# Segment sum of the hidden layer split over both partition halves of a PSUM bank, with the node degree counted in a separate matmul and carried on partition 96

A Trainium2 kernel in raw Bass, reviewed for correctness before it was run.

## The reference

~~~python
import numpy as np
import jax
import jax.numpy as jnp
def _softmax(x, axis=-1):
    return jax.nn.softmax(x, axis=axis)
def _gelu(x):
    return jax.nn.gelu(x, approximate=True)
def _silu(x):
    return jax.nn.silu(x)
def _sigmoid(x):
    return jax.nn.sigmoid(x)
def _layernorm(x, axis=-1, eps=1e-05):
    m = jnp.mean(x, axis=axis, keepdims=True)
    v = jnp.var(x, axis=axis, keepdims=True)
    return (x - m) / jnp.sqrt(v + eps)
def _scatter_add(tgt, idx, src, axis=0):
    return tgt.at[idx].add(src)
def _segment_sum(src, seg, n):
    return jax.ops.segment_sum(src, seg, n)
kernel_name = 'mk_gnn_preln_d2_gnn_r8_89a80f'
def setup_inputs(seed: int=0):
    np.random.seed(seed)
    _w = jnp.asarray
    def _rec_inputs():
        import jax
        import jax.numpy as jnp
        _gk = jax.random.key(seed)
        x = -0.0005121 + 1.001 * jax.random.normal(jax.random.fold_in(_gk, 1), (6250, 64), jnp.float32)
        _s = jax.random.randint(jax.random.fold_in(_gk, 2), (100000,), 0, 6250, jnp.int32)
        _d = jax.random.randint(jax.random.fold_in(_gk, 3), (100000,), 0, 6250, jnp.int32)
        _loop = jnp.arange(6250, dtype=jnp.int32)
        src = jnp.concatenate([_s, _d, _loop])
        dst = jnp.concatenate([_d, _s, _loop])
        _o = jnp.argsort(dst, stable=True)
        src = src[_o]
        dst = dst[_o]
        edge_attr_64 = 0.000189758 + 1.00013 * jax.random.normal(jax.random.fold_in(_gk, 11), (206250, 64), jnp.float32)
        edge_weight = jax.random.uniform(jax.random.fold_in(_gk, 13), (206250,), jnp.float32, 0.0, 0.999998)
        return (x, src, dst, edge_attr_64, edge_weight)
    x, src, dst, edge_attr_64, edge_weight = _rec_inputs()
    def _L0_gnn_setup():
        import jax, jax.numpy as jnp
        import numpy as np
        N, E = (6250, 100000)
        NODE_D, EDGE_D, HID = (64, 64, 64)
        key = jax.random.key(seed)
        ks = jax.random.split(key, 12)
        node_features = jax.random.normal(ks[0], (N, NODE_D), dtype=jnp.float32)
        edge_index = jax.random.randint(ks[1], (2, E), 0, N, dtype=jnp.int64)
        edge_features = jax.random.normal(ks[2], (E, EDGE_D), dtype=jnp.float32)
        s = 0.05
        W1 = jax.random.normal(ks[3], (NODE_D + EDGE_D, HID), dtype=jnp.float32) * s
        b1 = jax.random.normal(ks[4], (HID,), dtype=jnp.float32) * s
        W2 = jax.random.normal(ks[5], (HID, HID), dtype=jnp.float32) * s
        b2 = jax.random.normal(ks[6], (HID,), dtype=jnp.float32) * s
        U1 = jax.random.normal(ks[7], (NODE_D + HID, HID), dtype=jnp.float32) * s
        c1 = jax.random.normal(ks[8], (HID,), dtype=jnp.float32) * s
        U2 = jax.random.normal(ks[9], (HID, NODE_D), dtype=jnp.float32) * s
        c2 = jax.random.normal(ks[10], (NODE_D,), dtype=jnp.float32) * s
        return {'node_features': node_features, 'edge_index': edge_index, 'edge_features': edge_features, 'W1': W1, 'b1': b1, 'W2': W2, 'b2': b2, 'U1': U1, 'c1': c1, 'U2': U2, 'c2': c2}
    _L0_gnn_all = _L0_gnn_setup()
    _L0_gnn_in = {k: v for k, v in _L0_gnn_all.items() if k in ('W1', 'b1', 'W2', 'b2', 'U1', 'c1', 'U2', 'c2')}
    del _L0_gnn_all
    def _L1_gnn_setup():
        import jax, jax.numpy as jnp
        import numpy as np
        N_NODES = 6250
        N_EDGES = 100000
        D_FEAT = 64
        key = jax.random.key(seed)
        k1, k2, k3 = jax.random.split(key, 3)
        x = jax.random.normal(k1, (N_NODES, D_FEAT), dtype=jnp.float32)
        eidx = jax.random.randint(k2, (2, N_EDGES), 0, N_NODES, dtype=jnp.int64)
        enorm = jax.random.uniform(k3, (N_EDGES,), dtype=jnp.float32)
        return {'x': x, 'eidx': eidx, 'enorm': enorm}
    _L1_gnn_all = _L1_gnn_setup()
    _L1_gnn_in = {k: v for k, v in _L1_gnn_all.items() if k in ()}
    del _L1_gnn_all
    return {'x': x, 'src': src, 'dst': dst, 'edge_attr_64': edge_attr_64, 'edge_weight': edge_weight, 'L0_gnn_W1': _L0_gnn_in['W1'], 'L0_gnn_b1': _L0_gnn_in['b1'], 'L0_gnn_W2': _L0_gnn_in['W2'], 'L0_gnn_b2': _L0_gnn_in['b2'], 'L0_gnn_U1': _L0_gnn_in['U1'], 'L0_gnn_c1': _L0_gnn_in['c1'], 'L0_gnn_U2': _L0_gnn_in['U2'], 'L0_gnn_c2': _L0_gnn_in['c2']}
def reference(x, src, dst, edge_attr_64, edge_weight, L0_gnn_W1, L0_gnn_b1, L0_gnn_W2, L0_gnn_b2, L0_gnn_U1, L0_gnn_c1, L0_gnn_U2, L0_gnn_c2):
    import jax
    import jax.numpy as jnp
    def _L0_gnn_ref(node_features, edge_index, edge_features, W1, b1, W2, b2, U1, c1, U2, c2):
        import jax, jax.numpy as jnp
        import numpy as np
        N, E = (6250, 100000)
        NODE_D, EDGE_D, HID = (64, 64, 64)
        src = edge_index[0]
        dst = edge_index[1]
        src_features = node_features[src]
        msg_input = jnp.concatenate([src_features, edge_features], axis=-1)
        h = jax.nn.relu(msg_input @ W1 + b1)
        messages = h @ W2 + b2
        aggregated = jax.ops.segment_sum(messages, dst, num_segments=node_features.shape[0])
        update_input = jnp.concatenate([node_features, aggregated], axis=-1)
        g = jax.nn.relu(update_input @ U1 + c1)
        new_node_features = g @ U2 + c2
        return new_node_features
    def _L1_gnn_ref(x, eidx, enorm):
        import jax, jax.numpy as jnp
        import numpy as np
        N_NODES = 6250
        N_EDGES = 100000
        D_FEAT = 64
        sidx, tidx = (eidx[0], eidx[1])
        message = x[sidx] * enorm[:, None]
        res = jax.ops.segment_sum(message, tidx, num_segments=x.shape[0])
        return res
    edge_index = jnp.stack([src, dst])
    h = jnp.maximum(_layernorm(x, axis=-1), 0.0)
    x = x + _L0_gnn_ref(h, edge_index, edge_attr_64, L0_gnn_W1, L0_gnn_b1, L0_gnn_W2, L0_gnn_b2, L0_gnn_U1, L0_gnn_c1, L0_gnn_U2, L0_gnn_c2)
    h = jnp.maximum(_layernorm(x, axis=-1), 0.0)
    x = x + _L1_gnn_ref(h, edge_index, edge_weight)
    return x
_drawn_inputs = setup_inputs
def setup_inputs(seed=0):
    import zlib
    import numpy as np
    out = dict(_drawn_inputs(seed))
    spreads = {}
    factors = {'edge_attr_64': 3.034, 'L0_gnn_c1': 4.032, 'L0_gnn_b1': 2.75}
    for name, (base, spread) in spreads.items():
        noise = np.random.default_rng([zlib.crc32(name.encode()), seed]).standard_normal(out[name].shape)
        drawn = base * np.exp(spread * noise) if base else spread * noise
        out[name] = jnp.asarray(drawn.astype(out[name].dtype))
    for name, factor in factors.items():
        out[name] = (out[name] * factor).astype(out[name].dtype)
    return out
~~~

## The kernel before

This version passed the check below.

Parts that the change does not touch are left out, as marked.

~~~python
from contextlib import ExitStack
import concourse.bass as bass
from concourse import mybir
ALU = mybir.AluOpType
ACT = mybir.ActivationFunctionType
F32 = mybir.dt.float32
I32 = mybir.dt.int32
BF16 = mybir.dt.bfloat16
F16 = mybir.dt.float16
AX_X = mybir.AxisListType.X
ds = bass.ds
P = 128
D = 64
T = 8
GE = P * T
W = 40
RING = 3
TWO = 2
NP = 125
BLK = 5
CN = NP * BLK
BC = BLK * D
WT = 6
PARTS = 3
FAR = -20000.0
ROUND = 12582912.0
SLACK = 31.0
STAGE = 4
QUAD = 4
LATE = 2
BACK = 4
SPLIT = 3
PIECES = 10
SLOTS = 4
ALONE = 6
def steps(eng, count, unroll, body):
    assert count % unroll == 0
    for slot in range(unroll):
        body(slot, slot)
    with eng.Fori(1, count // unroll) as turn:
        for slot in range(unroll):
            body(turn * unroll + slot, slot)
def piped(eng, count, unroll, stages, between=None, alone=None):
    assert count % unroll == 0
    longest = max(lag for lag, _ in stages)
# ... lines 46 to 57 left out
    for c in range(count, count + longest):
        step(c, c % unroll)
def unrolled(count, stages, at, between):
    for c in range(count + max(lag for lag, _ in stages)):
        if c == at:
            between()
        for lag, body in stages:
            if 0 <= c - lag < count:
                body(c - lag, (c - lag) % 2)
def in_turns(eng, count, unroll, stages, alone):
    longest = max(lag for lag, _ in stages)
    whole = count // unroll
# ... lines 70 to 87 left out
def build(nc, x, src, dst, edge_attr, edge_weight, w1, b1, w2, b2, u1, c1, u2, c2, out):
    N = x.shape[0]
    E = src.shape[0]
    NB = N // NP
    CHUNKS = NB // BLK
    FULL = E // GE
    GROUPS = FULL + 1
    OVERLAP = FULL * GE - (E - GE)
    HALF = (GROUPS // 2 + 1, GROUPS // 2 - 1)
    BATCHES = GROUPS // 2
    TILES = GROUPS * T
    COLS = 2 * T * WT
    GC = T * WT
    ROW = NB * GC
    KEYS = NB * WT
    PARAMETERS = 9
    WINDOWS = -(-N // W)
# ... lines 105 to 107 left out
    SUMMED = [min(GROUPS, -int(-(CN * (c + 1) + SLACK) // per_group) + 1) for c in range(CHUNKS)]
    READY = [SUMMED[c] + 6 for c in range(CHUNKS)]
    QUADS = GROUPS // QUAD
    GAP = 4
# ... lines 112 to 115 left out
    LATE_AT, LATE_STEP, LATE_FRONT = {}, [], []
# ... lines 117 to 132 left out
    LATE_QUAD = [q for s in range(GROUPS) for _, _, q in LATE_AT[s]]
# ... lines 134 to 143 left out
    FIRST_PIECE = [sum(len(pieces(i)) for i in range(b)) for b in range(BATCHES + 1)]
    LAST_BATCH = [(SUMMED[c] - 1) // 2 for c in range(CHUNKS)]
    table1 = nc.dram_tensor("table1", (N, D), F32, kind="Internal").ap()
    table2 = nc.dram_tensor("table2", (N, D), F32, kind="Internal").ap()
    adjacency = nc.dram_tensor("adjacency", (GROUPS, P, ROW), F32, kind="Internal").ap()
    partial = nc.dram_tensor("partial", (P, BATCHES * COLS), F32, kind="Internal").ap()
    QCOLS = QUAD * GC
    CW = BLK * GC
    assert all(multiplied(b) > 0 for b in range(BATCHES))
    with ExitStack() as ctx:
        def sb(name, shape, dt=F32):
            return ctx.enter_context(nc.sbuf_tensor(name, shape, dt))
        def psum(name, shape):
            return ctx.enter_context(nc.psum_tensor(name, shape, F32))
        def sem(name):
            return ctx.enter_context(nc.semaphore(name))
# ... lines 160 to 163 left out
        row_sum = sb("row_sum", [NP, NB])
        mean = sb("mean", [NP, NB])
        var = sb("var", [NP, NB])
        std = sb("std", [NP, NB])
        rstd = sb("rstd", [NP, NB])
        sq = sb("sq", [NP, 2, BC])
        nodes = sb("nodes", [P, 2 * N + W])
        hT = nodes[0:D + 1, 0:N]
        acc1 = nodes[0:D + 1, N:]
        acc2 = nodes[0:D, 0:N + W]
        t_stage = sb("t_stage", [D + 1, 2, CN])
        stage = sb("stage", [P, max(STAGE * ROW, 10 * GE)])
        tiles = stage[:, 0:STAGE * ROW].rearrange("p (s h c) -> p s h c", s=STAGE, h=NB)
        early = stage[:, 0:10 * GE].rearrange("g (k h e) -> g k h e", k=5, h=2)
        wgt_g = early[:, 0]
        dst_i = early[:, 1].bitcast(I32)
        rel_g = early[:, 1]
        src_i = early[:, 2].bitcast(I32)
        hi_g = early[:, 2]
# ... lines 183 to 206 left out
        rings = sb("rings", [P, 3 * TWO * T * D + TWO * T * (D + 1)])
        eaT = rings[:, 0:TWO * T * D].rearrange("p (s a e) -> p s a e", s=TWO, e=P)
        pre = rings[:, TWO * T * D:2 * TWO * T * D].rearrange("p (s t f) -> p s t f", s=TWO, f=D)
        lo_g = rings[:, 0:2 * GE].rearrange("g (h e) -> g h e", h=2)
        ea_ring = rings[:, 2 * TWO * T * D:3 * TWO * T * D].rearrange("p (s f) -> p s f", s=TWO)
        hid = rings[:, 3 * TWO * T * D:].rearrange("p (s t f) -> p s t f", s=TWO, f=D + 1)
        rows = sb("rows", [P, RING, T, D])
        hot = sb("hot", [P, TWO, T, W])
        h_stage = hot[0:NP, :, :, :].rearrange("p s t w -> p (s t w)").rearrange("p (s f) -> p s f", s=2)
        key_now = sb("key_now", [P, T])
        QW = 2 * P
        KW = 2 * KEYS
        bld = sb("bld", [P, 2 * (QW + PARTS * QW + KW)])
        bld_bf = bld[:, :].bitcast(BF16)
        assert 2 * GROUPS * T <= 2 * (QW + PARTS * QW + KW) and PIECES * 4 * BLK * GC <= STAGE * ROW
        def quad(at, n):
            return bld_bf[:, 2 * at:2 * at + 4 * n].rearrange("p (e t) -> p e t", t=4)
        hot_eq = [quad(s * QW, P) for s in range(2)]
        hot_w = [[quad(2 * QW + s * (PARTS * QW + KW) + k * QW, P) for k in range(PARTS)] for s in range(2)]
# ... lines 226 to 242 left out
        ident = sb("ident", [P, P])
        ones = sb("ones", [P, P])
        iota = sb("iota", [P, 2 * W])
        eps = sb("eps", [P, 1])
        w1a = sb("w1a", [D + 1, D])
        w1b2 = sb("w1b2", [P, P])
        w2b = sb("w2b", [D + 1, D])
        w2bT = sb("w2bT", [D, D + 1])
        w2u = sb("w2u", [D + 1, D])
        u1a = sb("u1a", [D + 1, D])
        u1b = sb("u1b", [D, D])
        u2_s = sb("u2_s", [D + 1, D])
        twice = sb("twice", [P, D])
        pair = [psum(f"pair{i}", [P, 2, 512]) for i in range(4)]
        ea_bank = pair[0][:, 0, :]
        q_bank = pair[0][:, 1, :]
        sum_bank = pair[1][:, 0, :]
        mid_bank = pair[1][:, 1, :]
        build_bank = [pair[2][:, 0, :], pair[2][:, 1, :], pair[3][:, 0, :]]
# ... lines 262 to 325 left out
        t1_stored = [sem(f"t1_stored{s}") for s in range(2)]
        gathered = [sem(f"gathered{s}") for s in range(RING)]
        ea_loaded = [sem(f"ea_loaded{s}") for s in range(TWO)]
        ea_turned = sem("ea_turned")
        eaT_kept = sem("eaT_kept")
        q_made = sem("q_made")
        pre_made = sem("pre_made")
        hid_made = sem("hid_made")
        hot_made = sem("hot_made")
        acc_added = sem("acc_added")
        group_done = sem("group_done")
        eq_made = sem("eq_made")
        quad_made = sem("quad_made")
        tile_built = sem("tile_built")
        tile_kept = sem("tile_kept")
        adj_stored = [sem(f"adj_stored{s}") for s in range(STAGE)]
        direct_done = sem("direct_done")
        direct_kept = sem("direct_kept")
        late_loaded = [sem(f"late_loaded{s}") for s in range(LATE)]
# ... lines 345 to 398 left out
        def back_loads(n):
            return sum(LATE_FRONT[i] is not None or ready_for(2 * LATE_QUAD[i]) > 0
                       for i in range(n % BACK, n + 1, BACK))
        def half_of(bank, i):
            return bank[i % 2 * D:(i % 2 + 1) * D, :]
        def load_x(eng, c):
            eng.dma_start(by_block(chunked(x_all, c)), blocks(x, c)).then_inc(x_loaded[c], 16)
        def load_groups(eng, tile, dram, loaded):
            split = (HALF[0] - 1) * GE
            for h, g0, n, start in ((0, 1, HALF[0] - 1, 0), (1, 0, HALF[1], split)):
                many = n // 16 * 16
                of = dram[start:start + n * GE].rearrange("(g e) -> g e", e=GE)
                eng.dma_start(tile[g0:g0 + many, h, :], of[0:many, :]).then_inc(loaded, 16)
                eng.dma_start(tile[g0 + many:g0 + n, h, :], of[many:n, :]).then_inc(loaded, 16)
            eng.dma_start(tile[0:1, 0, :], dram[E - GE:E].rearrange("(o e) -> o e", o=1)).then_inc(loaded, 16)
        block = ctx.enter_context(nc.Block())
# ... lines 415 to 524 left out
            for s in range(2):
                sp.wait_ge(t1_stored[s], 16 * CHUNKS // 2)
                sp.wait_ge(out_stored[s], 16 * CHUNKS // 2)
        @block.gpsimd
        def _(pool):
            pool.memset(eps[:, :], 1e-5).then_inc(consts_set, 1)
            pool.memset(ones[:, :], 1.0).then_inc(consts_set, 1)
            pool.memset(ident[:, :], 0.0).then_inc(pool_step, 1)
            pool.memset(w1b2[:, :], 0.0).then_inc(pool_step, 1)
            pool.wait_ge(pool_step, 2)
            pool.affine_select(out=ident[:, :], in_=ident[:, :], compare_op=ALU.not_equal, fill=1.0, base=0,
                               pattern=[[-1, P]], channel_multiplier=1).then_inc(consts_set, 1)
            pool.iota(iota[:, :], [[1, 2 * W]], base=0, channel_multiplier=0,
                      allow_small_or_imprecise_dtypes=True).then_inc(consts_set, 1)
            pool.memset(bad[:, :], 0.0).then_inc(consts_set, 1)
            pool.memset(t_stage[:, :, :], 1.0).then_inc(consts_set, 1)
            pool.dma_start(w1a[0:D, :], w1[0:D, :]).then_inc(w1_loaded, 16)
            pool.dma_start(w1a[D:D + 1, :], b1.rearrange("(o f) -> o f", o=1)).then_inc(w1_loaded, 16)
            for to, of in ((w1b2[0:D, 0:D], w1[D:2 * D, :]),
                           (w1b2[D:P, D:P], w1[D:2 * D, :]), (w2b[0:D, :], w2),
                           (w2b[D:D + 1, :], b2.rearrange("(o f) -> o f", o=1)),
                           (u1a[0:D, :], u1[0:D, :]), (u1b[:, :], u1[D:2 * D, :]), (u2_s[0:D, :], u2),
                           (u1a[D:D + 1, :], c1.rearrange("(o f) -> o f", o=1)),
                           (u2_s[D:D + 1, :], c2.rearrange("(o f) -> o f", o=1))):
                pool.dma_start(to, of).then_inc(par_loaded, 16)
            for t in (t_base, t_max, t_min):
                pool.memset(t[:, :, :], 0.0).then_inc(consts_set, 1)
            pool.memset(base[:, :], 0.0).then_inc(consts_set, 1)
            pool.iota(least[:, :], [[HALF[0], 2]], base=-1, channel_multiplier=1,
                      allow_small_or_imprecise_dtypes=True).then_inc(consts_set, 1)
            pool.memset(t_cols[:, :, :], FAR).then_inc(consts_set, 1)
            pool.iota(col_off[:, :, :], [[W, 2], [0, T], [1, WT]], base=0, channel_multiplier=0,
                      allow_small_or_imprecise_dtypes=True).then_inc(consts_set, 1)
            pool.wait_ge(consts_set, 13)
            pool.memset(hT[D:D + 1, :], 1.0).then_inc(ones_set, 1)
            pool.wait_ge(ones_set, 1)
            pool.memset(acc1[:, :], 0.0).then_inc(consts_set, 1)
            pool.memset(hid[:, :, :, D:D + 1], 1.0).then_inc(consts_set, 1)
            pool.iota(iota_key[:, :], [[1, KEYS]], base=0, channel_multiplier=0,
                      allow_small_or_imprecise_dtypes=True).then_inc(iotas_set, 1)
            pool.iota(iota_lo[:, :, :], [[1, P], [0, 4]], base=0, channel_multiplier=0,
                      allow_small_or_imprecise_dtypes=True).then_inc(iotas_set, 1)
            pool.wait_ge(src_loaded, 80)
            for h in range(2):
                n = HALF[h]
                pool.tensor_copy(src_f[0:n, h, :], src_i[0:n, h, :]).then_inc(src_made, 1)
# ... lines 571 to 575 left out
            for h in range(2):
                n = HALF[h]
                pool.wait_ge(hi_made, h + 1)
                pool.tensor_scalar(hi_g[0:n, h, :], hi_g[0:n, h, :], ROUND, None, ALU.add).then_inc(hi_made, 1)
            for h in range(2):
                n = HALF[h]
                pool.wait_ge(hi_made, h + 3)
                pool.tensor_scalar(hi_g[0:n, h, :], hi_g[0:n, h, :], -ROUND, None, ALU.add).then_inc(hi_made, 1)
            def gather(table, g, slot):
                for t in range(T):
# ... lines 586 to 593 left out
            def gather2(g):
                if g >= RING:
                    pool.wait_ge(group_done, GROUPS + g - RING + 1)
                gather(table2, g, g % RING)
            pool.wait_ge(consts_set, 15)
            pool.wait_ge(iotas_set, 2)
            pool.wait_ge(ones_set, 1)
# ... lines 601 to 616 left out
        def _(act):
# ... lines 618 to 630 left out
            load_groups(act, wgt_g, edge_weight, wgt_loaded)
            act.wait_ge(consts_set, 1)
            act.activation(fast_f[0:NP, :], eps[0:NP, :], ACT.Sqrt)
            def stage_hT(c, slot):
# ... lines 635 to 637 left out
            def stage_t1(c, slot):
                wait_step(act, t1_made, c)
                act.copy(chunked(row_all, c), tall(slot)).then_inc(t1_staged, 1)
            def keep(j, to):
                h, q = j // 2 % 2, j % 2
                g0, n = first_of(h), HALF[h]
# ... lines 644 to 670 left out
            def make_hid(g, slot):
                wait_step(act, pre_made, g)
                wait_step(act, group_done, g - TWO)
                act.activation(hid[:, slot, :, 0:D], pre[:, slot, :, :], ACT.Relu).then_inc(hid_made, 1)
            def keep_tile(g, t):
                i = g * T + t
# ... lines 677 to 749 left out
            def stage_a(c, slot):
                wait_step(act, a_turned, c - 2)
                act.copy(t_stage[0:D, slot, :], acc2[:, ds(c * CN, CN)]).then_inc(a_staged, 1)
            def slow_eaT(g, slot):
                keep_eaT(g, slot, pair[slot][:, 0, :])
# ... lines 755 to 770 left out
        def _(pe):
            def hold():
                pe.sem_inc(pe_held, 1)
            pe.wait_ge(consts_set, 6)
            def turn_half(j):
                h, q = j // 2 % 2, j % 2
# ... lines 777 to 796 left out
            def make_t1(c, slot):
# ... lines 798 to 802 left out
                for b in range(BLK):
                    n0 = c * CN + b * NP
                    last = pe.matmul(tall(slot)[:, b * D:(b + 1) * D], hT[:, n0:n0 + NP], w1a[:, :],
                                     start=True, stop=True)
                last.then_inc(t1_made, 1)
            unrolled(CHUNKS, ((0, turn_h), (1, make_t1)), 4, turn_sources)
            for j in range(4, 12):
                pe.wait_ge(kept_act, j - 1)
                if j < 8:
                    pe.wait_ge(lo_made, 1 + (j - 4) // 2)
                else:
                    pe.wait_ge(wgt_loaded, 80)
                turn_half(j)
            pe.wait_ge(kept_act, 12)
            pe.wait_ge(par_loaded, 16 * PARAMETERS)
            pe.transpose(pair[3][0:D, 0, 0:D + 1], w2b[:, :], ident[0:D + 1, 0:D + 1]).then_inc(w2_turned, 1)
            pe.wait_ge(w2_kept, 1)
            pe.matmul(pair[3][0:D + 1, 1, 0:D], w2bT[:, :], u1b[:, :], start=True, stop=True).then_inc(w2u_made, 1)
            pe.wait_ge(w2u_kept, 1)
            pe.wait_ge(bad_made, 3)
            pe.matmul(pair[3][:, 0, 0:2 * T + 2], ones[:, :], bad[:, :], start=True, stop=True).then_inc(bad_summed, 1)
            pe.wait_ge(cols_made, 1)
            pe.wait_ge(t1_staged, CHUNKS)
            for h in range(2):
                n = HALF[h]
                pe.transpose(pair[2][:, h, 0:n], t_cols[0:n, h, :], ident[0:n, 0:n]).then_inc(cols_turned, 1)
            pe.wait_ge(base_set, 1)
# ... lines 830 to 843 left out
            pe.wait_ge(ones_set, 1)
            pe.wait_ge(consts_set, 15)
            pe.wait_ge(fast_made, 2)
            fast = pe.value_load(fast_i[0:1, 0:1], min_val=0, max_val=1)
# ... lines 848 to 854 left out
            def make_q(g, slot, bank):
                wait_step(pe, eaT_kept, g)
                for a in range(T // 2):
                    last = pe.matmul(bank[:, a * P:(a + 1) * P], eaT[:, slot, a, :], w1b2[:, :],
                                     start=True, stop=True)
                last.then_inc(q_made, 1)
            def segment(out, lhs, slot, hot_slot, m):
                for t in range(T):
                    last = pe.matmul(out[0:m, 0:W], lhs[:, slot, t, 0:m], hot[:, hot_slot, t, :],
                                     start=(t == 0), stop=(t == T - 1))
                return last
            def sum_hid(g, slot):
                wait_step(pe, hot_made, g)
                wait_step(pe, hid_made, g)
                wait_step(pe, acc_added, g - 1)
                segment(sum_bank, hid, slot, slot, D + 1).then_inc(group_done, 1)
            def build_tile(g, t):
                i = g * T + t
                q, u = i // 4, i % 4
                if u == 0:
                    pe.wait_ge(quad_made, q + 1)
                wait_count(pe, tile_kept, i - 2)
                for k in range(PARTS):
                    last = pe.matmul(build_bank[i % 3][:, 0:KEYS], hot_w[q % 2][k][:, :, u], hot_key[q % 2][:, u, :],
                                     start=(k == 0), stop=(k == PARTS - 1))
# ... lines 880 to 893 left out
            def late(s):
                for i, (n, c, q) in enumerate(LATE_AT.get(s, [])):
# ... lines 896 to 901 left out
                    for h in range(BLK):
                        last = pe.matmul(half_of(mid_bank, h)[:, i * QCOLS:(i + 1) * QCOLS],
                                         h2[:, (c * BLK + h) * D:(c * BLK + h + 1) * D], held[:, :, h, :],
                                         start=(h < 2), stop=(h >= BLK - 2))
                    last.then_inc(late_done, 1)
            def make_g(c, half):
                cols = (0, SPLIT * NP) if half == 0 else (SPLIT * NP, CN)
                if half == 0:
                    wait_count(pe, late_kept, late_by(SUMMED[c]))
                    pe.wait_ge(acc_added, SUMMED[c])
                    wait_count(pe, x1_made, c)
                else:
                    pe.wait_ge(g_staged, 2 * c + 1)
                for w, of in ((u1a, hT), (w2u, acc1)):
                    last = pe.matmul(mid_bank[0:D, 0:cols[1] - cols[0]], w[:, :],
                                     of[:, c * CN + cols[0]:c * CN + cols[1]], start=(w is u1a), stop=(w is w2u))
                last.then_inc(g_made, 1)
            def make_up(c):
                pe.wait_ge(g_staged, 2 * c + 2)
                for b in range(BLK):
                    last = pe.matmul(mid_bank[0:NP, b * D:(b + 1) * D], t_stage[:, 0, b * NP:(b + 1) * NP],
                                     u2_s[:, :], start=True, stop=True)
                last.then_inc(up_made, 1)
            def fast_groups():
                turn_ea(0, 0, ea_bank)
# ... lines 927 to 929 left out
                for s in range(GROUPS + 6):
                    if s < GROUPS:
                        for t in range(3):
                            build_tile(s, t)
                        if s + 1 < GROUPS:
                            pe.wait_ge(pre_made, s + 1)
                            make_q(s + 1, (s + 1) % TWO, q_bank)
                        for t in range(3, 5):
                            build_tile(s, t)
                        sum_hid(s, s % TWO)
                        for t in range(5, T):
                            build_tile(s, t)
                        if s + 2 < GROUPS:
                            pe.wait_ge(eaT_kept, s + 2)
                            turn_ea(s + 2, s % TWO, ea_bank)
                    b = s // 2 - 1
                    if 0 <= b < BATCHES and ready_for(b):
                        direct(b, s % 2)
                    late(s)
                    for c in range(CHUNKS):
                        if s == SUMMED[c]:
                            make_g(c, 0)
                        if s == SUMMED[c] + 1:
                            make_g(c, 1)
                        if s == SUMMED[c] + 2:
                            make_up(c)
            def multiply(b):
                bank = u_bank[b % 2]
                wait_count(pe, u_kept, b - 1)
                pe.wait_ge(s_loaded[b % SLOTS], 16 * (b // SLOTS + 1))
                pe.matmul(bank, ident[:, :], s_back[:, b % SLOTS, :], start=True, stop=False)
                for i, (low, high) in enumerate(pieces(b)):
                    n = FIRST_PIECE[b] + i
# ... lines 963 to 972 left out
            def turn_u(b):
                pe.wait_ge(u_kept, b + 1)
                wait_count(pe, u_turn_kept, b)
                pe.matmul(turn_bank, u_side[:, b % 2, :], twice[:, :], start=True, stop=True).then_inc(u_turned, 1)
            def put(b):
                pe.wait_ge(u_turn_kept, b + 1)
                pe.wait_ge(place_made, b + 1)
                wait_count(pe, acc2_added, 2 * b)
                pe.matmul(add_bank, u_turn[:, b % 2, :], place_hot[:, b % 2, :], start=True,
                          stop=True).then_inc(f_made, 1)
            def turn_sums(c):
                pe.wait_ge(acc2_added, 2 * (LAST_BATCH[c] + 1))
# ... lines 985 to 1008 left out
            def windows(product, made, g_made, g_done):
                hold()
                with pe.Fori(0, WINDOWS) as k:
                    pe.wait_ge(made, g_made * WINDOWS + k + 1)
                    product().then_inc(wseg_made, 1)
                    pe.wait_ge(wacc_added, g_done * WINDOWS + k + 1)
                pe.nop().then_inc(group_done, 1)
            def slow1(g, slot):
                wait_step(pe, hid_made, g)
# ... lines 1018 to 1055 left out
        def _(dve):
            def centre(n):
                def body(c, slot):
                    k = c + (n - 1) * CHUNKS
                    dve.tensor_reduce(of_chunk(row_sum, c), by_block(chunked(x_all, c)), AX_X,
                                      ALU.add).then_inc(ln_sum, 1)
                    wait_step(dve, ln_sum, k)
                    dve.tensor_scalar(of_chunk(mean, c), of_chunk(row_sum, c), 1.0 / D, None,
# ... lines 1064 to 1068 left out
            def variance(n):
                def body(c, slot):
                    wait_step(dve, ln_sq, c + (n - 1) * CHUNKS)
                    dve.tensor_reduce(of_chunk(var, c), by_block(sq[:, slot, :]), AX_X, ALU.add).then_inc(ln_var, 1)
                return body
            def normalise(n, c, to, staged):
                k = c + (n - 1) * CHUNKS
                wait_step(dve, ln_std, k)
# ... lines 1077 to 1088 left out
            def tiled(ap):
                return ap.rearrange("g (t e) -> g t e", t=T)
            dve.wait_ge(consts_set, 13)
            dve.wait_ge(dst_loaded, 80)
            for h in range(2):
# ... lines 1094 to 1101 left out
            for h in range(2):
                n = HALF[h]
                dve.wait_ge(t_rel_made, h + 1)
                dve.tensor_reduce(t_max[0:n, h, :], tiled(key_g[0:n, h, :]), AX_X, ALU.max).then_inc(t_range_made, 1)
                dve.tensor_reduce(t_min[0:n, h, :], tiled(key_g[0:n, h, :]), AX_X, ALU.min).then_inc(t_range_made, 1)
            dve.wait_ge(base_begun, 2)
            for h in range(2):
# ... lines 1109 to 1114 left out
            dve.wait_ge(t_off_made, 2)
            dve.tensor_tensor(t_end[:, :, :], t_off[:, :, :], t_max[:, :, :], ALU.add).then_inc(t_off_made, 1)
            dve.wait_ge(t_bad_made, 1)
            dve.scalar_tensor_tensor(out=t_bad[:, :, :], in0=t_max[:, :, :], scalar=WT - 0.5, in1=t_bad[:, :, :],
                                     op0=ALU.is_gt, op1=ALU.add).then_inc(t_bad_made, 1)
            for h in range(2):
                for o in range(2):
# ... lines 1122 to 1127 left out
            dve.scalar_tensor_tensor(out=t_bad[:, :, :], in0=t_off[:, :, :], scalar=0.0, in1=t_bad[:, :, :],
                                     op0=ALU.is_lt, op1=ALU.add).then_inc(t_bad_made, 1)
            dve.wait_ge(least_made, 1)
            for h in range(2):
# ... lines 1132 to 1136 left out
            dve.scalar_tensor_tensor(out=bad[:, 0:2 * T].rearrange("g (h t) -> g h t", t=T), in0=t_end[:, :, :],
                                     scalar=W - 0.5, in1=t_bad[:, :, :], op0=ALU.is_gt,
                                     op1=ALU.add).then_inc(bad_made, 1)
            for h in range(2):
                n = HALF[h]
                dve.wait_ge(hi_made, 5 + h)
                dve.scalar_tensor_tensor(out=lo_g[0:n, h, :], in0=hi_g[0:n, h, :], scalar=-float(NP),
                                         in1=src_f[0:n, h, :], op0=ALU.mult, op1=ALU.add).then_inc(lo_made, 1)
            for h in range(2):
                n = HALF[h]
                dve.wait_ge(hi_made, 5 + h)
                dve.scalar_tensor_tensor(out=key_g[0:n, h, :], in0=hi_g[0:n, h, :], scalar=float(WT),
                                         in1=key_g[0:n, h, :], op0=ALU.mult, op1=ALU.add
                                         ).then_inc(key_masked if h else key_made, 1)
                if h == 0:
                    dve.wait_ge(key_made, 1)
                    dve.memset(key_g[0:1, 0, 0:OVERLAP], FAR).then_inc(key_masked, 1)
            dve.wait_ge(w2_turned, 1)
            dve.tensor_copy(w2bT[:, :], pair[3][0:D, 0, 0:D + 1]).then_inc(w2_kept, 1)
            dve.wait_ge(w2u_made, 1)
            dve.tensor_copy(w2u[:, :], pair[3][0:D + 1, 1, 0:D]).then_inc(w2u_kept, 1)
            dve.wait_ge(bad_summed, 1)
            dve.tensor_reduce(bad_all[:, :], pair[3][:, 0, 0:2 * T + 2], AX_X, ALU.add).then_inc(bad_counted, 1)
            dve.wait_ge(bad_counted, 1)
            dve.tensor_scalar(fast_f[:, :], bad_all[:, :], 0.5, None, ALU.is_lt).then_inc(fast_made, 1)
            dve.wait_ge(fast_made, 1)
            dve.tensor_copy(fast_i[:, :], fast_f[:, :]).then_inc(fast_made, 1)
            dve.tensor_scalar(base[:, :], base[:, :], fast_f[:, :], None, ALU.mult).then_inc(base_set, 1)
            dve.tensor_tensor(twice[:, :], ident[:, 0:D], ident[:, D:P], ALU.add).then_inc(twice_made, 1)
            dve.wait_ge(base_set, 1)
            for h in range(2):
# ... lines 1168 to 1170 left out
                if h == 0:
                    dve.wait_ge(rel_made, 1)
                    dve.memset(rel_g[0:1, 0, 0:OVERLAP], FAR).then_inc(rel_masked, 1)
            def keep(j, to):
                h, q = j // 2 % 2, j % 2
                g0, n = first_of(h), HALF[h]
# ... lines 1177 to 1196 left out
            dve.wait_ge(iotas_set, 2)
            dve.wait_ge(consts_set, 15)
            fast = dve.value_load(fast_i[0:1, 0:1], min_val=0, max_val=1)
            iota_bc = iota[:, 0:W].rearrange("p (o w) -> p o w", o=1).to_broadcast([P, T, W])
# ... lines 1201 to 1204 left out
            def at_group(table, g):
                return table[:, g, :] if isinstance(g, int) else table[:, ds(g, 1), :].rearrange("p o t -> p (o t)")
            def add_product(g, place, bank):
                slot = place % TWO
                gathered_wait(dve, g, place % RING, 0)
                wait_step(dve, q_made, g)
                wait_step(dve, hid_made, g - TWO)
                dve.tensor_tensor(pre[:, slot, :, :], rows[:, place % RING, :, :],
                                  bank.rearrange("p (t f) -> p t f", f=D), ALU.add).then_inc(pre_made, 1)
            def make_hot(g):
                wait_step(dve, group_done, g - TWO)
                dve.tensor_tensor(hot[:, g % TWO, :, :], iota_bc, over_window(rel[:, g, :]),
                                  ALU.is_equal).then_inc(hot_made, 1)
            def add_sums(g):
                start = dve.value_load(base_row[0:1, g:g + 1], min_val=0, max_val=N)
                to = acc1[:, ds(start, W)]
                wait_step(dve, group_done, g)
                wait_step(dve, acc_added, g - 1)
                dve.tensor_tensor(to, to, sum_bank[0:D + 1, 0:W], ALU.add).then_inc(acc_added, 1)
            def make_quad(q):
                g, t = q // 2, q % 2 * 4
                wait_count(dve, tile_built, 4 * (q - 1))
                dve.tensor_tensor(hot_eq[q % 2], iota_lo[:, :, :], over(lo[:, g, t:t + 4], P), ALU.is_equal).then_inc(eq_made, 1)
                for u in range(4):
                    dve.tensor_scalar(hot_key[q % 2][:, u, :], iota_key[:, :], key[:, g, t + u:t + u + 1], None,
                                      ALU.is_equal)
                dve.wait_ge(eq_made, q + 1)
                for k in range(PARTS):
                    last = dve.tensor_tensor(hot_w[q % 2][k], hot_eq[q % 2], over(part[k][:, g, t:t + 4], P), ALU.mult)
                last.then_inc(quad_made, 1)
            def add_up(c, up):
                wait_step(dve, up_made, c)
                dve.tensor_tensor(chunked(x_all, c), chunked(x_all, c), up, ALU.add).then_inc(x1_made, 1)
                wait_step(dve, x1_made, c)
            def stage_h2(c, slot):
                normalise(2, c, chunked(row_all, c), h2_staged)
            def keep_late(s):
# ... lines 1242 to 1244 left out
                for i, (n, c, q) in enumerate(products):
                    to, of = late_sum[n % BACK], mid_bank[:, i * QCOLS:(i + 1) * QCOLS]
                    if LATE_FRONT[n] is not None or ready_for(2 * q):
                        dve.wait_ge(late_back[n % BACK], 16 * back_loads(n))
                        dve.tensor_tensor(to, of, to, ALU.add).then_inc(late_kept, 1)
                    else:
                        if n >= BACK:
                            dve.wait_ge(late_stored[n % BACK], 16 * (n // BACK))
                        dve.tensor_copy(to, of).then_inc(late_kept, 1)
            def fast_groups():
                make_quad(0)
                make_quad(1)
                for s in range(GROUPS + 6):
                    if s < GROUPS:
                        add_product(s, s, q_bank)
                        make_hot(s)
                    if 1 <= s <= GROUPS:
                        add_sums(s - 1)
                    keep_late(s - 1)
                    for q in (2 * s + 2, 2 * s + 3):
                        if q < 2 * GROUPS:
                            make_quad(q)
                    for c in range(CHUNKS):
                        if s == SUMMED[c] + 3:
                            add_up(c, mid_bank[0:NP, 0:BC])
                            centre(2)(c, 0)
                        if s == SUMMED[c] + 4:
                            variance(2)(c, 0)
                        if s == SUMMED[c] + 5:
                            stage_h2(c, 0)
            def put(b):
# ... lines 1276 to 1278 left out
                for o in range(2):
                    to = acc2[:, ds(starts[o], W)]
                    wait_count(dve, acc2_added, 2 * b + o)
                    dve.tensor_tensor(to, to, add_bank[:, o * W:(o + 1) * W], ALU.add).then_inc(acc2_added, 1)
            def fast_end():
                dve.wait_ge(tile_built, TILES)
                dve.memset(bld[:, 512:512 + 2 * P], 0.0).then_inc(pads_cleared, 1)
                dve.wait_ge(acc2_cleared, CHUNKS)
                for i in range(BATCHES + 4):
# ... lines 1288 to 1293 left out
                    for c in range(CHUNKS):
                        if i == LAST_BATCH[c] + 3:
                            dve.wait_ge(a_turned, c + 1)
                            dve.tensor_tensor(chunked(x_all, c), chunked(x_all, c), mid_bank[0:NP, 0:BC],
                                              ALU.add).then_inc(out_staged, 1)
            def windows(acc, m, g, done, weigh):
                n0 = (g + done) * WINDOWS
                dve.tensor_copy(key_now[:, :], at_group(rel, g)).then_inc(key_moved, 1)
                moved0 = (g + done) * (WINDOWS + 1)
                with dve.Fori(0, WINDOWS) as k:
# ... lines 1304 to 1310 left out
                    dve.tensor_scalar(key_now[:, :], key_now[:, :], -float(W), None,
                                      ALU.add).then_inc(key_moved, 1)
                    dve.wait_ge(wseg_made, n0 + k + 1)
                    to = acc[:, ds(k * W, W)]
                    dve.tensor_tensor(to, to, pair[3][0:m, 0, 0:W], ALU.add).then_inc(wacc_added, 1)
                    dve.wait_ge(wacc_added, n0 + k + 1)
            def slow1(g, place):
                add_product(g, place, pair[place % TWO][:, 1, :])
                windows(acc1, D + 1, g, 0, False)
                dve.wait_ge(group_done, g + 1)
            def slow2(g, slot):
                windows(acc2, D, g, GROUPS, True)
                dve.wait_ge(group_done, g + 1 + GROUPS)
            def slow_up(c, slot):
                add_up(c, tall(slot))
            def slow_out(c, slot):
                wait_step(dve, a_turned, c)
                dve.tensor_tensor(chunked(x_all, c), chunked(x_all, c), tall(slot),
                                  ALU.add).then_inc(out_staged, 1)
            with dve.If(fast > 0):
                fast_groups()
# ... lines 1332 to 1341 left out
_INS = ['x', 'src', 'dst', 'edge_attr_64', 'edge_weight', 'L0_gnn_W1', 'L0_gnn_b1', 'L0_gnn_W2', 'L0_gnn_b2',
        'L0_gnn_U1', 'L0_gnn_c1', 'L0_gnn_U2', 'L0_gnn_c2']
def kernel(**inputs):
# ... lines 1345 to 1350 left out
    for name in _INS:
        a = _np.ascontiguousarray(inputs[name])
        arrays[f"in_{name}_dram"] = a
        args.append(nc.dram_tensor(f"in_{name}_dram", a.shape, _mybir.dt.from_np(a.dtype), kind="ExternalInput").ap())
    shape = _np.asarray(inputs['x']).shape
    args.append(nc.dram_tensor("out_0_dram", shape, _mybir.dt.float32, kind="ExternalOutput").ap())
# ... lines 1357 to 1360 left out
~~~

## The change

The first layer's per-group segment sum used 65 output rows, 64 hidden features and a ones column that counts edges. The change sends even and odd edge tiles to the lower and upper 64 partitions of `sum_bank`, so that neighbouring matmuls use different column halves of the array. A stacked weight `w2u_twice` folds the two partial sums together in the update matmul. The edge count now comes from one matmul of `ones` with `hot_sum`, is kept on partition 96 beside `hT`, and meets the bias term `b2 @ U1b` in row 96 of `u1_deg`. `sum_hid` also moves behind `turn_ea` in the tensor engine's step, so the vector engine has time to make `hot_sum`.

~~~diff
--- before.py
+++ after.py
@@ -21,8 +21,9 @@
 CN = NP * BLK
 BC = BLK * D
 WT = 6
 PARTS = 3
+DEG = 96
 FAR = -20000.0
 ROUND = 12582912.0
 SLACK = 31.0
 STAGE = 4
@@ -169,8 +170,10 @@
         sq = sb("sq", [NP, 2, BC])
         nodes = sb("nodes", [P, 2 * N + W])
         hT = nodes[0:D + 1, 0:N]
         acc1 = nodes[0:D + 1, N:]
+        sums1 = nodes[:, N:]
+        beside = nodes[0:DEG + 1, 0:N]
         acc2 = nodes[0:D, 0:N + W]
         t_stage = sb("t_stage", [D + 1, 2, CN])
         stage = sb("stage", [P, max(STAGE * ROW, 10 * GE)])
         tiles = stage[:, 0:STAGE * ROW].rearrange("p (s h c) -> p s h c", s=STAGE, h=NB)
@@ -212,8 +215,9 @@
         hid = rings[:, 3 * TWO * T * D:].rearrange("p (s t f) -> p s t f", s=TWO, f=D + 1)
         rows = sb("rows", [P, RING, T, D])
         hot = sb("hot", [P, TWO, T, W])
         h_stage = hot[0:NP, :, :, :].rearrange("p s t w -> p (s t w)").rearrange("p (s f) -> p s f", s=2)
+        hot_sum = sb("hot_sum", [P, TWO, W])
         key_now = sb("key_now", [P, T])
         QW = 2 * P
         KW = 2 * KEYS
         bld = sb("bld", [P, 2 * (QW + PARTS * QW + KW)])
@@ -248,9 +252,12 @@
         w1b2 = sb("w1b2", [P, P])
         w2b = sb("w2b", [D + 1, D])
         w2bT = sb("w2bT", [D, D + 1])
         w2u = sb("w2u", [D + 1, D])
-        u1a = sb("u1a", [D + 1, D])
+        w2u_twice = sb("w2u_twice", [P, D])
+        b2_cols = sb("b2_cols", [D, D])
+        u1_deg = sb("u1_deg", [DEG + 1, D])
+        u1a = u1_deg[0:D + 1, :]
         u1b = sb("u1b", [D, D])
         u2_s = sb("u2_s", [D + 1, D])
         twice = sb("twice", [P, D])
         pair = [psum(f"pair{i}", [P, 2, 512]) for i in range(4)]
@@ -331,8 +338,9 @@
         q_made = sem("q_made")
         pre_made = sem("pre_made")
         hid_made = sem("hid_made")
         hot_made = sem("hot_made")
+        hot_summed = sem("hot_summed")
         acc_added = sem("acc_added")
         group_done = sem("group_done")
         eq_made = sem("eq_made")
         quad_made = sem("quad_made")
@@ -530,9 +538,10 @@
             pool.memset(eps[:, :], 1e-5).then_inc(consts_set, 1)
             pool.memset(ones[:, :], 1.0).then_inc(consts_set, 1)
             pool.memset(ident[:, :], 0.0).then_inc(pool_step, 1)
             pool.memset(w1b2[:, :], 0.0).then_inc(pool_step, 1)
-            pool.wait_ge(pool_step, 2)
+            pool.memset(u1_deg[:, :], 0.0).then_inc(pool_step, 1)
+            pool.wait_ge(pool_step, 3)
             pool.affine_select(out=ident[:, :], in_=ident[:, :], compare_op=ALU.not_equal, fill=1.0, base=0,
                                pattern=[[-1, P]], channel_multiplier=1).then_inc(consts_set, 1)
             pool.iota(iota[:, :], [[1, 2 * W]], base=0, channel_multiplier=0,
                       allow_small_or_imprecise_dtypes=True).then_inc(consts_set, 1)
@@ -555,11 +564,13 @@
             pool.memset(t_cols[:, :, :], FAR).then_inc(consts_set, 1)
             pool.iota(col_off[:, :, :], [[W, 2], [0, T], [1, WT]], base=0, channel_multiplier=0,
                       allow_small_or_imprecise_dtypes=True).then_inc(consts_set, 1)
             pool.wait_ge(consts_set, 13)
+            pool.memset(nodes[D:DEG + 1, 0:N], 0.0).then_inc(pool_step, 1)
+            pool.wait_ge(pool_step, 4)
             pool.memset(hT[D:D + 1, :], 1.0).then_inc(ones_set, 1)
             pool.wait_ge(ones_set, 1)
-            pool.memset(acc1[:, :], 0.0).then_inc(consts_set, 1)
+            pool.memset(sums1[:, :], 0.0).then_inc(consts_set, 1)
             pool.memset(hid[:, :, :, D:D + 1], 1.0).then_inc(consts_set, 1)
             pool.iota(iota_key[:, :], [[1, KEYS]], base=0, channel_multiplier=0,
                       allow_small_or_imprecise_dtypes=True).then_inc(iotas_set, 1)
             pool.iota(iota_lo[:, :, :], [[1, P], [0, 4]], base=0, channel_multiplier=0,
@@ -816,9 +827,11 @@
             pe.wait_ge(kept_act, 12)
             pe.wait_ge(par_loaded, 16 * PARAMETERS)
             pe.transpose(pair[3][0:D, 0, 0:D + 1], w2b[:, :], ident[0:D + 1, 0:D + 1]).then_inc(w2_turned, 1)
             pe.wait_ge(w2_kept, 1)
-            pe.matmul(pair[3][0:D + 1, 1, 0:D], w2bT[:, :], u1b[:, :], start=True, stop=True).then_inc(w2u_made, 1)
+            pe.matmul(pair[3][0:D + 1, 1, 0:D], w2bT[:, :], u1b[:, :], start=True, stop=True)
+            pe.matmul(pair[3][D:P, 1, D:2 * D], w2bT[:, 0:D], u1b[:, :], start=True, stop=True)
+            pe.matmul(pair[3][D:P, 1, 2 * D:3 * D], b2_cols[:, :], u1b[:, :], start=True, stop=True).then_inc(w2u_made, 1)
             pe.wait_ge(w2u_kept, 1)
             pe.wait_ge(bad_made, 3)
             pe.matmul(pair[3][:, 0, 0:2 * T + 2], ones[:, :], bad[:, :], start=True, stop=True).then_inc(bad_summed, 1)
             pe.wait_ge(cols_made, 1)
@@ -866,9 +879,14 @@
             def sum_hid(g, slot):
                 wait_step(pe, hot_made, g)
                 wait_step(pe, hid_made, g)
                 wait_step(pe, acc_added, g - 1)
-                segment(sum_bank, hid, slot, slot, D + 1).then_inc(group_done, 1)
+                for t in range(T):
+                    pe.matmul(half_of(sum_bank, t)[:, 0:W], hid[:, slot, t, 0:D], hot[:, slot, t, :],
+                              start=(t < 2), stop=(t >= T - 2))
+                wait_step(pe, hot_summed, g)
+                pe.matmul(sum_bank[D:P, W:2 * W], ones[:, 0:D], hot_sum[:, slot, :], start=True,
+                          stop=True).then_inc(group_done, 1)
             def build_tile(g, t):
                 i = g * T + t
                 q, u = i // 4, i % 4
                 if u == 0:
@@ -911,11 +929,12 @@
                     pe.wait_ge(acc_added, SUMMED[c])
                     wait_count(pe, x1_made, c)
                 else:
                     pe.wait_ge(g_staged, 2 * c + 1)
-                for w, of in ((u1a, hT), (w2u, acc1)):
+                for w, of in ((u1_deg, beside), (w2u_twice, sums1)):
                     last = pe.matmul(mid_bank[0:D, 0:cols[1] - cols[0]], w[:, :],
-                                     of[:, c * CN + cols[0]:c * CN + cols[1]], start=(w is u1a), stop=(w is w2u))
+                                     of[:, c * CN + cols[0]:c * CN + cols[1]], start=(w is u1_deg),
+                                     stop=(w is w2u_twice))
                 last.then_inc(g_made, 1)
             def make_up(c):
                 pe.wait_ge(g_staged, 2 * c + 2)
                 for b in range(BLK):
@@ -935,14 +954,14 @@
                             pe.wait_ge(pre_made, s + 1)
                             make_q(s + 1, (s + 1) % TWO, q_bank)
                         for t in range(3, 5):
                             build_tile(s, t)
-                        sum_hid(s, s % TWO)
                         for t in range(5, T):
                             build_tile(s, t)
                         if s + 2 < GROUPS:
                             pe.wait_ge(eaT_kept, s + 2)
                             turn_ea(s + 2, s % TWO, ea_bank)
+                        sum_hid(s, s % TWO)
                     b = s // 2 - 1
                     if 0 <= b < BATCHES and ready_for(b):
                         direct(b, s % 2)
                     late(s)
@@ -1151,11 +1170,15 @@
                 if h == 0:
                     dve.wait_ge(key_made, 1)
                     dve.memset(key_g[0:1, 0, 0:OVERLAP], FAR).then_inc(key_masked, 1)
             dve.wait_ge(w2_turned, 1)
-            dve.tensor_copy(w2bT[:, :], pair[3][0:D, 0, 0:D + 1]).then_inc(w2_kept, 1)
+            dve.tensor_copy(w2bT[:, :], pair[3][0:D, 0, 0:D + 1])
+            dve.tensor_copy(b2_cols[:, :], pair[3][0:D, 0, D:D + 1].to_broadcast([D, D])).then_inc(w2_kept, 1)
             dve.wait_ge(w2u_made, 1)
-            dve.tensor_copy(w2u[:, :], pair[3][0:D + 1, 1, 0:D]).then_inc(w2u_kept, 1)
+            dve.tensor_copy(w2u[:, :], pair[3][0:D + 1, 1, 0:D])
+            dve.tensor_copy(w2u_twice[0:D, :], pair[3][0:D, 1, 0:D])
+            dve.tensor_copy(w2u_twice[D:P, :], pair[3][D:P, 1, D:2 * D])
+            dve.tensor_copy(u1_deg[DEG:DEG + 1, :], pair[3][DEG:DEG + 1, 1, 2 * D:3 * D]).then_inc(w2u_kept, 1)
             dve.wait_ge(bad_summed, 1)
             dve.tensor_reduce(bad_all[:, :], pair[3][:, 0, 0:2 * T + 2], AX_X, ALU.add).then_inc(bad_counted, 1)
             dve.wait_ge(bad_counted, 1)
             dve.tensor_scalar(fast_f[:, :], bad_all[:, :], 0.5, None, ALU.is_lt).then_inc(fast_made, 1)
@@ -1216,12 +1239,17 @@
                 dve.tensor_tensor(hot[:, g % TWO, :, :], iota_bc, over_window(rel[:, g, :]),
                                   ALU.is_equal).then_inc(hot_made, 1)
             def add_sums(g):
                 start = dve.value_load(base_row[0:1, g:g + 1], min_val=0, max_val=N)
-                to = acc1[:, ds(start, W)]
+                to, count = sums1[:, ds(start, W)], nodes[DEG:DEG + 1, ds(start, W)]
                 wait_step(dve, group_done, g)
                 wait_step(dve, acc_added, g - 1)
-                dve.tensor_tensor(to, to, sum_bank[0:D + 1, 0:W], ALU.add).then_inc(acc_added, 1)
+                dve.tensor_tensor(to, to, sum_bank[:, 0:W], ALU.add)
+                dve.tensor_tensor(count, count, sum_bank[DEG:DEG + 1, W:2 * W], ALU.add).then_inc(acc_added, 1)
+            def sum_hot(g):
+                wait_step(dve, hot_made, g)
+                dve.tensor_reduce(hot_sum[:, g % TWO, :], hot[:, g % TWO, :, :].rearrange("p t w -> p w t"), AX_X,
+                                  ALU.add).then_inc(hot_summed, 1)
             def make_quad(q):
                 g, t = q // 2, q % 2 * 4
                 wait_count(dve, tile_built, 4 * (q - 1))
                 dve.tensor_tensor(hot_eq[q % 2], iota_lo[:, :, :], over(lo[:, g, t:t + 4], P), ALU.is_equal).then_inc(eq_made, 1)
@@ -1259,8 +1287,10 @@
                         add_product(s, s, q_bank)
                         make_hot(s)
                     if 1 <= s <= GROUPS:
                         add_sums(s - 1)
+                    if s < GROUPS:
+                        sum_hot(s)
                     keep_late(s - 1)
                     for q in (2 * s + 2, 2 * s + 3):
                         if q < 2 * GROUPS:
                             make_quad(q)
~~~

## The check

The check is the build for the chip, then a run in the instruction-level simulator with its race detector on. The run must end, and the outputs must be finite and agree with the reference within bounds. The ways it can end:

A. it passes
B. a data race: two accesses to the same memory (SBUF, PSUM or DRAM) that nothing orders, a PSUM bank conflict among them
C. a semaphore race: a wait that different increments can meet, or an increment or clear that is not ordered with a wait and can change what the wait sees
D. deadlock or hang: instructions wait on each other for ever, whether the build finds the cycle, the simulator stops, or the run times out
E. NaN or inf turns up in an output or on the way
F. wrong values: finite, but they differ from the reference by more than the check allows
G. a read of memory that was never written or still holds another tile's data, or an access out of bounds
H. the build refuses the kernel: no space, an operand or instruction that the hardware rules do not allow, or a check of the builder such as low-precision accumulation
I. the chip stops the program with an error

## The review, before the run

**Order of engines after the move (deadlock).** At step s the tensor engine now runs all eight `build_tile`, `make_q(s+1)` and `turn_ea(s+2)` before `sum_hid(s)`.
- `sum_hid(s)` needs `hot_summed` from `sum_hot(s)`. That follows `add_sums(s-1)`, which needs only `group_done` from `sum_hid(s-1)`, one step earlier.
- The visible waiters on `group_done` of group s are `add_sums(s)` in vector step s+1, `make_hot(s+2)` and `make_hid(s+2)`. None is needed for tiles 5 to 7 of group s.
- `make_quad(2s+3)` waits for 8s+8 built tiles, all in tensor step s.
- `make_q(s+1)` already waits for `eaT_kept`, so the wait before `turn_ea(s+2)` adds nothing. No cycle found.

**`sum_bank`.** Even t writes partitions 0–63 and odd t writes 64–127.
- `start=(t < 2)` clears each half's quadrants once; `late` already uses this pattern.
- The count matmul uses `start=True` on 64–127, columns 40–79, after the odd group is closed. As the Trainium skill's PSUM page says, this clears written-bits and leaves data, so columns 0–39 survive. `make_t1` already relies on this.
- Both vector reads precede the `acc_added` increment, which sits on the second add. `wait_step(pe, acc_added, g - 1)` guards the next write, so there is no bank conflict.

**`hot` and `hot_sum`, two slots.** `sum_hot(g)` waits for its own `hot_made`. The count matmul waits for `hot_summed` and then raises `group_done`. `make_hot(g)` waits for `group_done` of g-2, which covers both readers of `hot` and the reader of `hot_sum`.

**Increments on the last instruction only.** Several vector copies now share one `w2_kept` or `w2u_kept`. `make_quad` already does this for `hot_key`, and in-order completion covers it.

**`nodes`.**
- Rows 64–96 of the first N columns are zeroed, `pool_step` 4 is waited for, and row 64 is then set to 1.
- `sums1` is zeroed over all 128 partitions under the existing `consts_set`. The vector engine waits for 15 before the groups start.
- `u1_deg` is zeroed before the wait for `pool_step` 3, and its DMAs come after. Rows 65–95 are therefore zero in both operands, so no NaN enters.

**Row 96 running over the end.** `nodes[DEG:DEG + 1, ds(start, W)]` can pass column N into `sums1[96, 0:40]`. Columns at or beyond N have no edges, so it adds zero. For group 0, which holds the last edges, `make_g(0)` waits for `acc_added` before it reads those cells. Adds within one group cannot overlap, and groups are ordered by `acc_added`.

**Reads by `make_g(c)`.** Row 96 uses the same windows as `sums1`, so the existing `SUMMED[c]` bound also separates later counts from chunk c.

**Algebra.** `w2bT[:, 0:D]` gives `W2 @ U1b` on partitions 64–127. `b2_cols` repeats b2, so every row of its product is `b2 @ U1b`, and row 96 is copied. Row 64 still pairs 1 with c1. Counts are exact in fp32. `"p t w -> p w t"` with `AX_X` sums over t.

**Shapes and hardware rules.** Partition starts are 0, 64 and 96, with lengths that fit. The row-96 add has one SBUF and one PSUM input. K is 64, 97 and 128. The bank use is columns 0–191 in setup and 0–79 in the loop. The other branch still uses `w2u`, `u1a` and `acc1`, whose shapes are unchanged.

**Least trust.** The left-out declarations matter most. About 832 more bytes per partition are allocated (`hot_sum`, `w2u_twice`, `b2_cols`) in a kernel that already fills most of SBUF. A left-out view of the upper partitions of `nodes` would collide with `sums1`. Nothing shown does so.

Chances: A 0.80, B 0.06, C 0.01, D 0.03, E 0.01, F 0.03, G 0.01, H 0.04, I 0.01.

Forecast: A

## The result

The version passed the check. It also gave the right result on a Trainium2 chip.

## An earlier try

An earlier version of this change failed with a data race:

~~~text
RaceCondition: Serialization hazard (Pool instruction with Q7 core 4 writing SBUF partitions 64-79 then Pool instruction with Q7 core 0 writing SBUF partitions 64-79): the earlier instruction is Pool instruction #8 and engine Pool is only synchronized with Pool instructions through #4 when the current instruction issues; two Q7 cores both reading, or both writing, the same 16 SBUF partitions at the same time can corrupt data and hang the Pool engine (seen on trn2 hardware). Make the Pool engine wait for the earlier instruction's completion before it issues the current one.
Earlier instruction:
I-3258 :  PL Memset out=[dt.float32@w1b2_set:[[128, 128], [1, 128]]] mode=Const constant=0  update:S[pool_step]++1
Current instruction:
I-3259 :  PL Memset out=[dt.float32@u1_deg_set+4096:[[64, 33], [1, 64]]] mode=Const constant=0  update:S[pool_step]++1
~~~

From that version to this one:

~~~diff
--- before.py
+++ after.py
@@ -533,19 +533,19 @@
             for s in range(2):
                 sp.wait_ge(t1_stored[s], 16 * CHUNKS // 2)
                 sp.wait_ge(out_stored[s], 16 * CHUNKS // 2)
         @block.gpsimd
         def _(pool):
             pool.memset(eps[:, :], 1e-5).then_inc(consts_set, 1)
             pool.memset(ones[:, :], 1.0).then_inc(consts_set, 1)
             pool.memset(ident[:, :], 0.0).then_inc(pool_step, 1)
             pool.memset(w1b2[:, :], 0.0).then_inc(pool_step, 1)
-            pool.memset(u1_deg[D:DEG + 1, :], 0.0).then_inc(pool_step, 1)
+            pool.memset(u1_deg[:, :], 0.0).then_inc(pool_step, 1)
             pool.wait_ge(pool_step, 3)
             pool.affine_select(out=ident[:, :], in_=ident[:, :], compare_op=ALU.not_equal, fill=1.0, base=0,
                                pattern=[[-1, P]], channel_multiplier=1).then_inc(consts_set, 1)
             pool.iota(iota[:, :], [[1, 2 * W]], base=0, channel_multiplier=0,
                       allow_small_or_imprecise_dtypes=True).then_inc(consts_set, 1)
             pool.memset(bad[:, :], 0.0).then_inc(consts_set, 1)
             pool.memset(t_stage[:, :, :], 1.0).then_inc(consts_set, 1)
             pool.dma_start(w1a[0:D, :], w1[0:D, :]).then_inc(w1_loaded, 16)
             pool.dma_start(w1a[D:D + 1, :], b1.rearrange("(o f) -> o f", o=1)).then_inc(w1_loaded, 16)
~~~

## Which parts matter

Each of these was run through the same check:

- the change without its part at lines 534 to 561 (from `pool.wait_ge(pool_step, 2)`) of the kernel before: read memory that it had not written, or went out of bounds ("RuntimeError: Attempt to read data for sbuf tensor nodes (id: 14) accessed memory that's partially uninitialized")
- the change without its part at lines 820 to 917 (from `pe.matmul(pair[3][0:D + 1, 1, 0:D], w2bT[:, :], u1b[:, :], start=True,`) of the kernel before: read memory that it had not written, or went out of bounds ("RuntimeError: Attempt to read data for psum tensor pair3 (id: 4) accessed memory that's partially uninitialized")
- the change without its part at lines 1155 to 1263 (from `dve.tensor_copy(w2bT[:, :], pair[3][0:D, 0, 0:D + 1]).then_inc(w2_kept`) of the kernel before: read memory that it had not written, or went out of bounds ("RuntimeError: Attempt to read data for sbuf tensor b2_cols (id: 60) accessed memory that's uninitialized")

## Why

**Pool memsets and Q7 cores.** The earlier try decides this place. It zeroed `u1_deg[D:DEG + 1, :]`, which starts at partition 64. The tool message shows core 4 writing partitions 64–79 for `w1b2` and core 0 writing the same partitions for `u1_deg`, with Pool synchronised only through instruction #4. The two tensors are different, so the clash is over the partitions that a core serves, not over bytes.

`pool.memset(u1_deg[:, :], 0.0)` starts at partition 0. Partitions that both memsets write are then written by the same core in each, and the check asked for no wait between them.

`pool.memset(nodes[D:DEG + 1, 0:N], 0.0)` also starts at 64, but it is fenced on both sides. `pool.wait_ge(consts_set, 13)` stands before it and `pool.wait_ge(pool_step, 4)` after it. `pool.wait_ge(ones_set, 1)` then separates the row-64 memset from the 128-partition `sums1` memset.

The full-height zeroing also covers the rows that the `u1a` DMAs fill. `pool.wait_ge(pool_step, 3)` comes before those DMAs; a 2 left there would not have covered the third memset (not run).

**First writes.** Three runs with a part left out stopped on unwritten memory.
- Without the Pool part, the read of `nodes` failed. The message does not name the rows.
- Without the tensor engine part, the read of `pair3` failed. This fits the vector copies from `pair[3][D:P, 1, D:2 * D]`, whose producing matmul was gone.
- Without the vector part, `b2_cols` was read with no writer.

**Written-bits in `sum_bank`.** Even t writes partitions 0–63 and odd t writes 64–127, and `start=(t < 2)` clears each half once. With `start=(t == 0)` the loop itself would not clear the odd half. It would lean on the clear that the count matmul of the group before does on 64–127, and the first group would have no such clear (not run).

The count matmul clears bits on 64–127 with `start=True`. It stands after the t loop, so the odd sum is complete and its data stay. Inside the loop, that clear would make the next odd matmul overwrite the partial sum (not run).

**Release of `sum_bank`.** The vector engine reads it twice, and `acc_added` is raised only by the second add. `wait_step(pe, acc_added, g - 1)` holds the next group's matmuls. The same increment lets `make_g` read both `sums1` and row 96. An increment on the first add would have left the count unordered (not run).

**Order of engines.** In vector step s, `sum_hot(s)` precedes `make_quad(2s+2)` and `make_quad(2s+3)`, which need 8s+4 and 8s+8 tiles. Tiles of group s use quads 2s and 2s+1, which are issued before vector step s. In tensor step s all eight tiles precede `sum_hid(s)`. `sum_hid(s)` waits for `sum_hot(s)`, which comes after `add_sums(s-1)`, and that needs from the tensor engine only the previous group's `group_done`. No cycle forms. By the same order the old place of `sum_hid` would also not close one (not run).

**Numbers.** Rows 65–95 are zero in `u1_deg` and in `beside`. Row 64 pairs `c1` with 1, and row 96 pairs `b2 @ U1b` with the edge count. `w2u_twice` repeats `W2 @ U1b` for the two partial sums.

**Not settled.** No run varies the `start` flags, the place of the increments or the place of `sum_hid` on its own. No message names the branch of `dve.If(fast > 0)` that ran. The failed read of `nodes` without the Pool part fits `add_sums` or `make_g`, which the printed lines call in `fast_groups`, so the unchanged slow branch on the new buffers rests on reading.

## On a chip

The version was run on a Trainium2 chip and gave the right result, so the usual gap after a simulator pass is closed for that run. A single right result does not show that a timing-dependent clash is absent. The tool message says that the Pool hazard can corrupt data and hang the engine on trn2 hardware, and in this version its absence rests on the memset's start partition and the printed waits.

## The review in hindsight

The forecast was right. The steps it leaned on were the count matmul after the closed odd group, the release on the second add, and the step order around `sum_hot` and `make_quad`; all three stand in printed lines.

One real gap remains. The review settled the `u1_deg` memset with "`u1_deg` is zeroed before the wait for `pool_step` 3, and its DMAs come after." That checks the memset against the DMAs, and not against the Pool memset of `w1b2` just before it. For `nodes` the review names the wait for `pool_step` 4 between two Pool memsets. No line asks which Q7 core serves which partitions, although the change adds two Pool memsets and one of them starts at partition 64.

The Trainium skill's GPSIMD Engine Reference says that consecutive Pool instructions are not a barrier between cores. The earlier try failed at just this point. The review's text would have read almost the same on that version, because the same wait followed the memset there. The printed version avoids this hazard because the memset of `u1_deg` starts at partition 0 and that of `nodes` lies between waits.

## What to carry to other kernels

When Pool instructions follow each other with no wait, compare their start partitions as well as their bytes: the tool message shows an instruction that starts at partition 64 using core 0 where a full-height one uses core 4. Starting the second memset at partition 0 removed the clash here, where neither instruction touches the other's bytes; where one reads or rewrites what the other wrote, check for a semaphore wait between them as well. When a matmul is widened to more partitions or rows, list every new region in SBUF and PSUM and name its first writer; all three runs with a part left out failed on such a read. In a shared PSUM bank whose groups open with a clearing matmul, as here, check that each quadrant a group writes gets its clearing flag once per group and that a later clearing matmul on the same quadrant comes only after the group there is complete.
